# Load and split each adapter's weights once per adapter instead of once per four-sequence unit, with a visit table, conditional splits and parity branches on the tensor engine

A Trainium2 kernel in raw Bass, reviewed for correctness before it was run.

## The reference

~~~python
import numpy as np
import jax
import jax.numpy as jnp
def _softmax(x, axis=-1):
    return jax.nn.softmax(x, axis=axis)
def _gelu(x):
    return jax.nn.gelu(x, approximate=True)
def _silu(x):
    return jax.nn.silu(x)
def _sigmoid(x):
    return jax.nn.sigmoid(x)
def _layernorm(x, axis=-1, eps=1e-05):
    m = jnp.mean(x, axis=axis, keepdims=True)
    v = jnp.var(x, axis=axis, keepdims=True)
    return (x - m) / jnp.sqrt(v + eps)
def _scatter_add(tgt, idx, src, axis=0):
    return tgt.at[idx].add(src)
def _segment_sum(src, seg, n):
    return jax.ops.segment_sum(src, seg, n)
kernel_name = 'mk_cond_resid_d2_seqx_r8_b74d69'
def setup_inputs(seed: int=0):
    np.random.seed(seed)
    _w = jnp.asarray
    def _rec_inputs():
        import jax
        import jax.numpy as jnp
        _rk = jax.random.key(seed)
        x = -7.109e-05 + 0.9999 * jax.random.normal(jax.random.fold_in(_rk, 1), (64, 32, 512), jnp.float32)
        _lenS = 32 - jax.random.randint(jax.random.fold_in(_rk, 7), (64,), 0, max(1, 32 // 4) + 1, jnp.int32)
        _lenS2 = 32 - jax.random.randint(jax.random.fold_in(_rk, 8), (64,), 0, max(1, 32 // 4) + 1, jnp.int32)
        itok_B_0_15 = jax.random.randint(jax.random.fold_in(_rk, 11), (64,), 0, 16, jnp.int32)
        itok_B_0_23 = jax.random.randint(jax.random.fold_in(_rk, 12), (64,), 0, 24, jnp.int32)
        return (x, itok_B_0_15, itok_B_0_23)
    x, itok_B_0_15, itok_B_0_23 = _rec_inputs()
    def _L0_cond_setup():
        import jax, jax.numpy as jnp
        import numpy as np
        MAX_LORAS = 16
        IN, OUT = (512, 512)
        B, S = (8, 256)
        key = jax.random.key(seed)
        k1, k2, k3 = jax.random.split(key, 3)
        x = jax.random.normal(k1, (B, S, IN), dtype=jnp.float32)
        adapter_ids = jax.random.randint(k2, (B,), 0, MAX_LORAS)
        weight = jax.random.normal(k3, (MAX_LORAS, OUT, IN), dtype=jnp.float32) * 0.02
        return {'x': x, 'adapter_ids': adapter_ids, 'weight': weight}
    _L0_cond_all = _L0_cond_setup()
    _L0_cond_in = {k: v for k, v in _L0_cond_all.items() if k in ('weight',)}
    del _L0_cond_all
    def _L1_cond_setup():
        import jax, jax.numpy as jnp
        import numpy as np
        R = 16
        ALPHA = 32
        SCALING = ALPHA / R
        SLOTS = 32
        IN_F = 512
        OUT_F = 512
        B, T = (8, 128)
        key = jax.random.key(seed)
        k1, k2, k3, k4, k5, k6 = jax.random.split(key, 6)
        x = jax.random.normal(k1, (B, T, IN_F), dtype=jnp.float32)
        adapter_mapping = jax.random.randint(k2, (B,), 0, SLOTS, dtype=jnp.int32)
        W = jax.random.normal(k3, (OUT_F, IN_F), dtype=jnp.float32) * 0.02
        b = jax.random.normal(k4, (OUT_F,), dtype=jnp.float32) * 0.02
        lora_As = jax.random.normal(k5, (SLOTS, IN_F, R), dtype=jnp.float32) * 0.02
        lora_Bs = jax.random.normal(k6, (SLOTS, R, OUT_F), dtype=jnp.float32) * 0.02
        return {'x': x, 'adapter_mapping': adapter_mapping, 'W': W, 'b': b, 'lora_As': lora_As, 'lora_Bs': lora_Bs}
    _L1_cond_all = _L1_cond_setup()
    _L1_cond_in = {k: v for k, v in _L1_cond_all.items() if k in ('W', 'b', 'lora_As', 'lora_Bs')}
    del _L1_cond_all
    return {'x': x, 'itok_B_0_15': itok_B_0_15, 'itok_B_0_23': itok_B_0_23, 'L0_cond_weight': _L0_cond_in['weight'], 'L1_cond_W': _L1_cond_in['W'], 'L1_cond_b': _L1_cond_in['b'], 'L1_cond_lora_As': _L1_cond_in['lora_As'], 'L1_cond_lora_Bs': _L1_cond_in['lora_Bs']}
def reference(x, itok_B_0_15, itok_B_0_23, L0_cond_weight, L1_cond_W, L1_cond_b, L1_cond_lora_As, L1_cond_lora_Bs):
    import jax
    import jax.numpy as jnp
    def _L0_cond_ref(x, adapter_ids, weight):
        import jax, jax.numpy as jnp
        import numpy as np
        MAX_LORAS = 16
        IN, OUT = (512, 512)
        B, S = (8, 256)
        w = weight[adapter_ids]
        return jnp.einsum('bsi,boi->bso', x, w)
    def _L1_cond_ref(x, adapter_mapping, W, b, lora_As, lora_Bs):
        import jax, jax.numpy as jnp
        import numpy as np
        R = 16
        ALPHA = 32
        SCALING = ALPHA / R
        SLOTS = 32
        IN_F = 512
        OUT_F = 512
        B, T = (8, 128)
        base_out = jnp.einsum('bti,oi->bto', x, W) + b
        A = lora_As[adapter_mapping]
        Bm = lora_Bs[adapter_mapping]
        lora_h = jnp.einsum('bti,bir->btr', x, A)
        lora_out = jnp.einsum('btr,bro->bto', lora_h, Bm)
        return base_out + lora_out * SCALING
    x = x + _L0_cond_ref(x, itok_B_0_15, L0_cond_weight)
    x = x + _L1_cond_ref(x, itok_B_0_23, L1_cond_W, L1_cond_b, L1_cond_lora_As, L1_cond_lora_Bs)
    return x
_drawn_inputs = setup_inputs
def setup_inputs(seed=0):
    import zlib
    import numpy as np
    out = dict(_drawn_inputs(seed))
    spreads = {}
    factors = {'L1_cond_b': 3.658}
    for name, (base, spread) in spreads.items():
        noise = np.random.default_rng([zlib.crc32(name.encode()), seed]).standard_normal(out[name].shape)
        drawn = base * np.exp(spread * noise) if base else spread * noise
        out[name] = jnp.asarray(drawn.astype(out[name].dtype))
    for name, factor in factors.items():
        out[name] = (out[name] * factor).astype(out[name].dtype)
    return out
~~~

## The kernel before

This version passed the check below.

~~~python
import concourse.bass as bass
from concourse import mybir
from contextlib import ExitStack
B, T, D = 64, 32, 512
NA, SLOTS, R = 16, 32, 16
SCALING = 2.0
P = 128
C = D // P
G = P // T
MAXU = NA + (B - NA) // G
TABU = MAXU + 3
NSLOT = G * TABU
TILES = B // G
PAIRS = TILES // 2
NW = 4
RANKS = B + G
LT, IOTA, K4, B32, P32, P16, ODD, EVEN, ONE, MASK, IDENT = 0, 64, 192, 208, 240, 241, 242, 243, 244, 308, 564
NCONST = IDENT + P
PLAN_ONEHOT, PLAN_ALL = 2, 20
T_ADAPTER, T_RANK, T_COUNT, T_FIRST = 0, 32, 64, 65
def two_adapter_layers(nc, x, meta, weights, w1, bias, lora_a, lora_b, consts, out):
    f32, f32r, i32 = mybir.dt.float32, mybir.dt.float32r, mybir.dt.int32
    ALU, ACT, AX = mybir.AluOpType, mybir.ActivationFunctionType, mybir.AxisListType
    ctx = ExitStack()
    with ctx:
        def sb(name, shape, dt=f32):
            return ctx.enter_context(nc.sbuf_tensor(name, shape, dt))
        def bank(name):
            return ctx.enter_context(nc.psum_tensor(name, [P, 512], f32))
        def sem(name):
            return ctx.enter_context(nc.semaphore(name))
        cst = sb("cst", [P, NCONST])
        ident = cst[:, IDENT:IDENT + P]
        mt = sb("mt", [B, 66], i32)
        mf = sb("mf", [B, 66])
        same = sb("same", [B, B])
        within = sb("within", [B, 1])
        onehot = sb("onehot", [B, NA])
        below = sb("below", [B, NA])
        count = sb("count", [B, NA])
        fours = sb("fours", [B, NA, NA])
        units_of = sb("units_of", [B, NA])
        prod = sb("prod", [B, 2, NA])
        before = sb("before", [B, 2])
        n_units = sb("n_units", [B, 1])
        first = sb("first", [1, 1])
        slot_rank = sb("slot_rank", [B, 2])
        rank_m = sb("rank_m", [B, 1])
        place = sb("place", [B, NSLOT + B])
        m16 = sb("m16", [B, 32])
        table = sb("table", [1, 96], i32)
        rows = sb("rows", [P, TABU + TILES], i32)
        odd_part = sb("odd_part", [P, PAIRS])
        even_part = sb("even_part", [P, PAIRS])
        lora_rows = sb("lora_rows", [P, PAIRS], i32)
        w_raw = sb("w_raw", [P, NW, C, D])
        w_hi = sb("w_hi", [P, 2, C, D], f32r)
        w_lo = sb("w_lo", [P, 2, C, D], f32r)
        w1_raw = sb("w1_raw", [P, C, D])
        w1_hi = sb("w1_hi", [P, C, D], f32r)
        w1_lo = sb("w1_lo", [P, C, D], f32r)
        x_tok = sb("x_tok", [P, 4, D])
        xT_hi = sb("xT_hi", [P, 2, D], f32r)
        xT_lo = sb("xT_lo", [P, 2, D], f32r)
        y_tok = sb("y_tok", [P, 2, D])
        x1T = sb("x1T", [P, C, RANKS * T])
        x1_hi = sb("x1_hi", [P, 2, C, 2 * P], f32r)
        x1_lo = sb("x1_lo", [P, 2, C, 2 * P], f32r)
        a_raw = sb("a_raw", [P, 2, D])
        b_raw = sb("b_raw", [P, 2, D])
        a_hi = sb("a_hi", [P, D], f32r)
        a_lo = sb("a_lo", [P, D], f32r)
        b_hi = sb("b_hi", [P, D], f32r)
        b_lo = sb("b_lo", [P, D], f32r)
        h_own = sb("h_own", [P, 2 * P])
        h_hi = sb("h_hi", [P, 2 * P], f32r)
        h_lo = sb("h_lo", [P, 2 * P], f32r)
        bias_sb = sb("bias_sb", [P, D])
        o_tok = sb("o_tok", [P, 4, D])
        Y = [bank("Y0"), bank("Y1")]
        YT = [bank("YT0"), bank("YT1")]
        XT = [bank("XT0"), bank("XT1")]
        Hb = bank("Hb")
        S = bank("S")
        counts_ps = S[0:B, 0:NA]
        table_ps = S[0:1, 32:32 + 96]
        rows_ps = S[:, 128:128 + TABU + TILES]
        lora_ps = Hb[:, 0:2 * PAIRS]
        s_cst, s_ident, s_meta = sem("s_cst"), sem("s_ident"), sem("s_meta")
        s_w1, s_bias = sem("s_w1"), sem("s_bias")
        w_in = [sem(f"w_in{k}") for k in range(NW)]
        x_in = [sem(f"x_in{k}") for k in range(4)]
        a_in = [sem(f"a_in{k}") for k in range(2)]
        b_in = [sem(f"b_in{k}") for k in range(2)]
        o_out = [sem(f"o_out{k}") for k in range(4)]
        s_plan = sem("s_plan")
        first_ready = sem("first_ready")
        counts_ready = sem("counts_ready")
        tables_ps_ready = sem("tables_ps_ready")
        table_ready = sem("table_ready")
        lora_rows_ready = sem("lora_rows_ready")
        x_turned, x_hi_ready, x_lo_ready = sem("x_turned"), sem("x_hi_ready"), sem("x_lo_ready")
        w_hi_ready = sem("w_hi_ready")
        w_lo01_ready, w_lo2_ready, w_lo3_ready = sem("w_lo01_ready"), sem("w_lo2_ready"), sem("w_lo3_ready")
        mm_half, mm_done, y_ready, y_turned, x1_ready = sem("mm_half"), sem("mm_done"), sem("y_ready"), sem("y_turned"), sem("x1_ready")
        w1_diag, w1_hi_ready, w1_lo_ready = sem("w1_diag"), sem("w1_hi_ready"), sem("w1_lo_ready")
        x1_hi_ready, x1_lo_ready = sem("x1_hi_ready"), sem("x1_lo_ready")
        a_turned, a_hi_ready, a_lo_ready = sem("a_turned"), sem("a_hi_ready"), sem("a_lo_ready")
        b_hi_ready, b_lo_ready = sem("b_hi_ready"), sem("b_lo_ready")
        h_done, h_own_ready, h_hi_ready, h_lo_ready = sem("h_done"), sem("h_own_ready"), sem("h_hi_ready"), sem("h_lo_ready")
        tile_done, o_free = sem("tile_done"), sem("o_free")
        o_ready = [sem("o_ready0"), sem("o_ready1")]
        row_at = sb("row_at", [P, 4], i32)
        row_copied, row_seen = sem("row_copied"), sem("row_seen")
        block = ctx.enter_context(nc.Block())
        def all_units(eng, unit, after_first=None):
            n = eng.value_load(table[0:1, T_COUNT:T_COUNT + 1], min_val=NA, max_val=MAXU)
            ran = eng.alloc_register(f"ran_{eng.engine.name}")
            last_k = eng.alloc_register(f"last_k_{eng.engine.name}")
            unit(0, 0)
            if after_first:
                after_first()
            unit(1, 1)
            with eng.Fori(2, n, 4) as v:
                unit(v, 2)
                unit(v + 1, 3)
                eng.reg_mov(ran, v + 2)
                eng.reg_mov(last_k, 2)
                with eng.If(v + 2 < n):
                    unit(v + 2, 0)
                    unit(v + 3, 1)
                    eng.reg_mov(ran, v + 4)
                    eng.reg_mov(last_k, 0)
            return eng.snap(ran, min_val=NA, max_val=MAXU), eng.snap(last_k, min_val=0, max_val=2)
        def all_pairs(eng, pair):
            with eng.Fori(0, PAIRS // 2 - 1) as half:
                g = 2 * half
                pair(g, 0, False)
                pair(g + 1, 1, False)
            pair(PAIRS - 2, 0, False)
            pair(PAIRS - 1, 1, True)
        @block.sync
        def _(sp):
            sp.dma_start(mt[:, :], meta).then_inc(s_meta, 16)
            sp.dma_start(cst[:, MASK:NCONST], consts[:, MASK:NCONST]).then_inc(s_ident, 16)
            sp.dma_start(w1_raw[:, :, :], w1).then_inc(s_w1, 16)
            def adapter_in(u, k, column):
                a = sp.value_load(table[0:1, bass.ds(column, 1)], min_val=0, max_val=NA - 1)
                if not isinstance(u, int):
                    sp.wait_ge(w_lo2_ready, u - 2)
                    sp.wait_ge(w_lo3_ready, u - 2)
                sp.dma_start(w_raw[:, k, :, :], weights[bass.ds(a, 1), :, :, :]).then_inc(w_in[k], 16)
            sp.wait_ge(first_ready, 1)
            adapter_in(0, 0, T_FIRST)
            sp.wait_ge(table_ready, 4)
            n = sp.value_load(table[0:1, T_COUNT:T_COUNT + 1], min_val=NA, max_val=MAXU)
            for u in range(1, 4):
                adapter_in(u, u, T_ADAPTER + u)
            with sp.Fori(4, n, 4) as v:
                adapter_in(v, 0, T_ADAPTER + v)
                adapter_in(v + 1, 1, T_ADAPTER + v + 1)
                with sp.If(v + 2 < n):
                    adapter_in(v + 2, 2, T_ADAPTER + v + 2)
                    adapter_in(v + 3, 3, T_ADAPTER + v + 3)
            sp.dma_start(bias_sb[:, :], bias).then_inc(s_bias, 16)
        @block.gpsimd
        def _(pool):
            def gather_x(u, k):
                if not isinstance(u, int) or u >= 4:
                    pool.wait_ge(y_ready, u - 3)
                if isinstance(u, int):
                    at = rows[:, u:u + 1]
                else:
                    pool.tensor_copy(row_at[:, k:k + 1], rows[:, bass.ds(u, 1)]).then_inc(row_copied, 1)
                    pool.wait_ge(row_copied, u - 3)
                    pool.sem_inc(row_seen, 1)
                    at = row_at[:, k:k + 1]
                pool.indirect_dma_start(x_tok[:, k, :], None, x, bass.IndirectOffsetOnAxis(ap=at, axis=0))\
                    .then_inc(x_in[k], 16)
            def gather_lora(g):
                for raw, rows_of, landed in ((a_raw, lora_a, a_in), (b_raw, lora_b, b_in)):
                    pool.indirect_dma_start(raw[:, g % 2, :], None, rows_of,
                                            bass.IndirectOffsetOnAxis(ap=lora_rows[:, g:g + 1], axis=0))\
                        .then_inc(landed[g % 2], 16)
            pool.sem_inc(o_free, 4)
            pool.sem_inc(row_copied, 1)
            pool.wait_ge(s_w1, 16)
            pool.wait_ge(s_ident, 16)
            for c in range(C):
                block_c = w1_raw[:, c, P * c:P * c + P]
                pool.tensor_tensor(block_c, block_c, ident, ALU.add).then_inc(w1_diag, 1)
            pool.wait_ge(table_ready, 1)
            for u in range(3):
                gather_x(u, u)
            pool.wait_ge(table_ready, 4)
            def unit(u, k):
                q = k % 2
                pool.wait_ge(w_hi_ready, 2 * u + 2)
                pool.tensor_tensor(w_lo[:, q, 3, :], w_raw[:, k, 3, :], w_hi[:, q, 3, :], ALU.subtract)\
                    .then_inc(w_lo3_ready, 1)
                gather_x(u + 3, (k + 3) % 4)
            n = pool.value_load(table[0:1, T_COUNT:T_COUNT + 1], min_val=NA, max_val=MAXU)
            unit(0, 0)
            unit(1, 1)
            pool.wait_ge(lora_rows_ready, 1)
            gather_lora(0)
            with pool.Fori(2, n, 4) as v:
                unit(v, 2)
                unit(v + 1, 3)
                with pool.If(v + 2 < n):
                    unit(v + 2, 0)
                    unit(v + 3, 1)
            gather_lora(1)
            for g in range(PAIRS):
                if g + 2 < PAIRS:
                    pool.wait_ge(a_turned, g + 1)
                    pool.wait_ge(b_hi_ready, g + 1)
                    pool.wait_ge(b_lo_ready, g + 1)
                    gather_lora(g + 2)
                for s in range(2):
                    t = 2 * g + s
                    pool.wait_ge(o_ready[s], g + 2)
                    pool.indirect_dma_start(out, bass.IndirectOffsetOnAxis(ap=rows[:, TABU + t:TABU + t + 1], axis=0),
                                            o_tok[:, t % 4, :], None).then_inc(o_out[t % 4], 16)
                    if t >= 2:
                        pool.wait_ge(o_out[(t - 2) % 4], 16 * ((t - 2) // 4 + 1))
                        pool.sem_inc(o_free, 1)
            for k in range(4):
                pool.wait_ge(o_out[k], 16 * TILES // 4)
        @block.scalar
        def _(act):
            act.dma_start(cst[:, 0:MASK], consts[:, 0:MASK]).then_inc(s_cst, 16)
            act.sem_inc(x1_ready, 1)
            act.wait_ge(w1_diag, C)
            act.activation(w1_hi[:, :, :], w1_raw[:, :, :], ACT.Copy).then_inc(w1_hi_ready, 1)
            def take_x1(u, k):
                r = act.value_load(table[0:1, bass.ds(T_RANK + u, 1)], min_val=0, max_val=B)
                act.wait_ge(y_turned, u + 1)
                act.wait_ge(x1_ready, u + 1)
                act.activation(x1T[:, :, bass.ds(T * r, P)], YT[k % 2][:, :].rearrange("p (c t) -> p c t", c=C),
                               ACT.Copy).then_inc(x1_ready, 1)
            def unit(u, k):
                q = k % 2
                act.wait_ge(w_in[k], 4 * (u - k) + 16)
                late = k >= 2 or not isinstance(u, int)
                if late:
                    act.wait_ge(mm_half, u - 1)
                act.activation(w_hi[:, q, 0:2, :], w_raw[:, k, 0:2, :], ACT.Copy).then_inc(w_hi_ready, 1)
                if late:
                    act.wait_ge(mm_done, u - 1)
                act.activation(w_hi[:, q, 2:4, :], w_raw[:, k, 2:4, :], ACT.Copy).then_inc(w_hi_ready, 1)
                act.wait_ge(x_turned, u + 1)
                act.activation(xT_hi[:, q, :], XT[q][:, :], ACT.Copy).then_inc(x_hi_ready, 1)
                if not isinstance(u, int):
                    take_x1(u - 2, k)
            act.wait_ge(table_ready, 4)
            n, _ = all_units(act, unit)
            def round_a(g):
                act.wait_ge(a_turned, g + 1)
                act.wait_ge(h_done, g + 1)
                act.activation(a_hi[:, :], S[:, :], ACT.Copy).then_inc(a_hi_ready, 1)
            def round_b(g, k):
                act.wait_ge(b_in[k], 8 * (g - k) + 16)
                act.wait_ge(tile_done, 2 * g + 1)
                act.activation(b_hi[:, :], b_raw[:, k, :], ACT.Copy).then_inc(b_hi_ready, 1)
            act.wait_ge(x1_ready, n - 1)
            act.activation(x1_hi[:, 0, :, :], x1T[:, :, 0:2 * P], ACT.Copy).then_inc(x1_hi_ready, 1)
            take_x1(n - 2, 0)
            round_b(0, 0)
            round_a(0)
            take_x1(n - 1, 1)
            act.wait_ge(x1_ready, n + 1)
            def pair(g, k, last):
                act.wait_ge(tile_done, 2 * g + 1)
                if not last:
                    act.activation(x1_hi[:, 1 - k, :, :], x1T[:, :, bass.ds(2 * P * (g + 1), 2 * P)], ACT.Copy)\
                        .then_inc(x1_hi_ready, 1)
                act.wait_ge(h_own_ready, g + 1)
                act.activation(h_hi[:, :], h_own[:, :], ACT.Copy).then_inc(h_hi_ready, 1)
                if not last:
                    round_a(g + 1)
                    round_b(g + 1, 1 - k)
            all_pairs(act, pair)
        @block.tensor
        def _(pe):
            pe.sem_inc(tile_done, 1)
            pe.sem_inc(h_done, 1)
            pe.wait_ge(s_cst, 16)
            pe.wait_ge(s_ident, 16)
            pe.wait_ge(s_plan, PLAN_ONEHOT)
            pe.matmul(counts_ps, cst[0:B, ONE:ONE + B], onehot[:, :], start=True, stop=True).then_inc(counts_ready, 1)
            pe.wait_ge(s_plan, PLAN_ALL)
            pe.matmul(table_ps[:, T_ADAPTER:T_ADAPTER + TABU], mf[:, 64:65], place[:, 0:NSLOT:G], start=True, stop=True)
            pe.matmul(table_ps[:, T_RANK:T_RANK + TABU], rank_m[:, :], place[:, 0:NSLOT:G], start=True, stop=True)
            for j in range(G):
                mm = pe.matmul(rows_ps[T * j:T * j + T, :], cst[0:B, B32:B32 + T], place[:, j:NSLOT + B:G],
                               start=True, stop=True)
            mm.then_inc(tables_ps_ready, 1)
            for j in range(G):
                for e in range(2):
                    mm = pe.matmul(lora_ps[T * j:T * j + T, PAIRS * e:PAIRS * (e + 1)], m16[:, :],
                                   place[:, NSLOT + 2 * j + e:NSLOT + B:8], start=True, stop=True)
            mm.then_inc(tables_ps_ready, 1)
            def turn_x(u, k):
                pe.wait_ge(x_in[k], 4 * (u - k) + 16)
                if k >= 2 or not isinstance(u, int):
                    pe.wait_ge(x_lo_ready, u - 1)
                for c in range(C):
                    mm = pe.transpose(XT[k % 2][:, P * c:P * c + P], x_tok[:, k, P * c:P * c + P], ident)
                mm.then_inc(x_turned, 1)
            def turn_y(u, k):
                q = k % 2
                pe.wait_ge(y_ready, u + 1)
                if k >= 2 or not isinstance(u, int):
                    pe.wait_ge(x1_ready, u)
                for c in range(C):
                    mm = pe.transpose(YT[q][:, P * c:P * c + P], y_tok[:, q, P * c:P * c + P], ident)
                mm.then_inc(y_turned, 1)
            def unit(u, k):
                q = k % 2
                for c in range(C):
                    if c == 0:
                        pe.wait_ge(x_lo_ready, u + 1)
                        pe.wait_ge(w_lo01_ready, u + 1)
                    if c == 1:
                        turn_x(u + 1, (k + 1) % 4)
                    if c == 2:
                        if not (isinstance(u, int) and u == 0):
                            turn_y(u - 1, (k - 1) % 4)
                        pe.wait_ge(w_lo2_ready, u + 1)
                    if c == 3:
                        pe.wait_ge(w_lo3_ready, u + 1)
                    xc = slice(P * c, P * c + P)
                    pe.matmul(Y[q][:, :], xT_hi[:, q, xc], w_hi[:, q, c, :], start=(c == 0), stop=False)
                    pe.matmul(Y[q][:, :], xT_hi[:, q, xc], w_lo[:, q, c, :], start=False, stop=False)
                    mm = pe.matmul(Y[q][:, :], xT_lo[:, q, xc], w_hi[:, q, c, :], start=False, stop=(c == C - 1))
                    if c == 1:
                        mm.then_inc(mm_half, 1)
                mm.then_inc(mm_done, 1)
            def turn_a(g, k):
                pe.wait_ge(a_in[k], 8 * (g - k) + 16)
                for c in range(C):
                    mm = pe.transpose(S[:, P * c:P * c + P], a_raw[:, k, P * c:P * c + P], ident)
                mm.then_inc(a_turned, 1)
            turn_x(0, 0)
            n, _ = all_units(pe, unit)
            pe.wait_ge(lora_rows_ready, 1)
            turn_a(0, 0)
            turn_y(n - 1, 1)
            pe.wait_ge(w1_lo_ready, 1)
            def base(s, k, chunks):
                ts = slice(P * s, P * s + P)
                for c in chunks:
                    pe.matmul(Y[s][:, :], x1_hi[:, k, c, ts], w1_hi[:, c, :], start=(c == 0), stop=False)
                    pe.matmul(Y[s][:, :], x1_hi[:, k, c, ts], w1_lo[:, c, :], start=False, stop=False)
                    pe.matmul(Y[s][:, :], x1_lo[:, k, c, ts], w1_hi[:, c, :], start=False, stop=False)
            def adapted(s):
                ts = slice(P * s, P * s + P)
                pe.matmul(Y[s][:, :], h_hi[:, ts], b_hi[:, :], start=False, stop=False)
                pe.matmul(Y[s][:, :], h_hi[:, ts], b_lo[:, :], start=False, stop=False)
                pe.matmul(Y[s][:, :], h_lo[:, ts], b_hi[:, :], start=False, stop=True).then_inc(tile_done, 1)
            def pair(g, k, last):
                pe.wait_ge(x1_lo_ready, g + 1)
                pe.wait_ge(o_ready[0], g + 1)
                base(0, k, range(C))
                pe.wait_ge(a_lo_ready, g + 2)
                for c in range(C):
                    ac = slice(P * c, P * c + P)
                    pe.matmul(Hb[:, 0:2 * P], a_hi[:, ac], x1_hi[:, k, c, :], start=(c == 0), stop=False)
                    pe.matmul(Hb[:, 0:2 * P], a_hi[:, ac], x1_lo[:, k, c, :], start=False, stop=False)
                    mm = pe.matmul(Hb[:, 0:2 * P], a_lo[:, ac], x1_hi[:, k, c, :], start=False, stop=(c == C - 1))
                mm.then_inc(h_done, 1)
                if not last:
                    turn_a(g + 1, 1 - k)
                pe.wait_ge(o_ready[1], g + 1)
                base(1, k, range(C - 1))
                pe.wait_ge(h_lo_ready, g + 2)
                pe.wait_ge(b_lo_ready, g + 1)
                adapted(0)
                base(1, k, range(C - 1, C))
                adapted(1)
            all_pairs(pe, pair)
        @block.vector
        def _(dve):
            steps = [0]
            def step(ins):
                steps[0] += 1
                ins.then_inc(s_plan, 1)
            def settle():
                dve.wait_ge(s_plan, steps[0])
            for credited in (a_lo_ready, h_lo_ready, o_ready[0], o_ready[1]):
                dve.sem_inc(credited, 1)
            iota = cst[0:B, IOTA:IOTA + P]
            dve.wait_ge(s_meta, 16)
            step(dve.tensor_copy(mf[:, :], mt[:, :]))
            settle()
            dve.wait_ge(s_cst, 16)
            step(dve.tensor_scalar(onehot[:, :], iota[:, 0:NA], mf[:, 64:65], None, ALU.is_equal))
            assert steps[0] == PLAN_ONEHOT
            step(dve.tensor_reduce(first[:, :], mf[0:1, 0:B], AX.X, ALU.min))
            step(dve.scalar_tensor_tensor(same[:, :], mf[:, 0:B], mf[:, 64:65], cst[0:B, LT:LT + B],
                                          ALU.is_equal, ALU.mult))
            step(dve.tensor_scalar(below[:, :], iota[:, 0:NA], mf[:, 64:65], None, ALU.is_lt))
            settle()
            dve.tensor_copy(table[:, T_FIRST:T_FIRST + 1], first[:, :]).then_inc(first_ready, 1)
            dve.wait_ge(counts_ready, 1)
            step(dve.tensor_copy(count[:, :], counts_ps))
            settle()
            step(dve.tensor_tensor(fours[:, :, :], count[:, :].unsqueeze(2).to_broadcast([B, NA, NA]),
                                   cst[0:B, K4:K4 + NA].unsqueeze(1).to_broadcast([B, NA, NA]), ALU.is_gt))
            step(dve.tensor_reduce(within[:, :], same[:, :], AX.X, ALU.add))
            step(dve.tensor_tensor(prod[:, 1, :], count[:, :], below[:, :], ALU.mult))
            settle()
            step(dve.tensor_reduce(units_of[:, :], fours[:, :, :], AX.X, ALU.add))
            settle()
            step(dve.tensor_tensor(prod[:, 0, :], units_of[:, :], below[:, :], ALU.mult))
            step(dve.tensor_reduce(n_units[:, :], units_of[:, :], AX.X, ALU.add))
            settle()
            step(dve.tensor_reduce(before[:, :], prod[:, :, :], AX.X, ALU.add))
            step(dve.tensor_copy(table[:, T_COUNT:T_COUNT + 1], n_units[0:1, :]))
            settle()
            step(dve.scalar_tensor_tensor(slot_rank[:, 0:1], before[:, 0:1], float(G), within[:, :], ALU.mult, ALU.add))
            step(dve.tensor_tensor(slot_rank[:, 1:2], before[:, 1:2], within[:, :], ALU.add))
            settle()
            step(dve.tensor_scalar(place[:, 0:NSLOT], iota[:, 0:NSLOT], slot_rank[:, 0:1], None, ALU.is_equal))
            step(dve.tensor_scalar(place[:, NSLOT:NSLOT + B], iota[:, 0:B], slot_rank[:, 1:2], None, ALU.is_equal))
            step(dve.tensor_scalar(rank_m[:, :], slot_rank[:, 1:2], float(-B), None, ALU.add))
            step(dve.tensor_scalar(m16[:, :], cst[0:B, ONE:ONE + 32], mf[:, 65:66], float(R), ALU.mult, ALU.mult))
            assert steps[0] == PLAN_ALL
            dve.wait_ge(tables_ps_ready, 1)
            dve.tensor_scalar(rows[:, :], rows_ps, cst[:, P32:P32 + 1], None, ALU.add).then_inc(table_ready, 1)
            dve.tensor_copy(table[:, T_ADAPTER:T_ADAPTER + TABU], table_ps[:, T_ADAPTER:T_ADAPTER + TABU])\
                .then_inc(table_ready, 1)
            dve.tensor_scalar(table[:, T_RANK:T_RANK + TABU], table_ps[:, T_RANK:T_RANK + TABU], float(B), None,
                              ALU.add).then_inc(table_ready, 2)
            dve.wait_ge(tables_ps_ready, 2)
            dve.tensor_scalar(odd_part[:, :], lora_ps[:, PAIRS:2 * PAIRS], cst[:, ODD:ODD + 1], cst[:, P16:P16 + 1],
                              ALU.mult, ALU.add).then_inc(s_plan, 1)
            dve.tensor_scalar(even_part[:, :], lora_ps[:, 0:PAIRS], cst[:, EVEN:EVEN + 1], None, ALU.mult)\
                .then_inc(s_plan, 1)
            dve.wait_ge(s_plan, PLAN_ALL + 2)
            dve.tensor_tensor(lora_rows[:, :], even_part[:, :], odd_part[:, :], ALU.add).then_inc(lora_rows_ready, 1)
            def add_x(u, q, x_of_u):
                dve.wait_ge(mm_done, u + 1)
                dve.tensor_tensor(y_tok[:, q, :], Y[q][:, :], x_of_u, ALU.add).then_inc(y_ready, 1)
            def unit(u, k):
                q = k % 2
                if not isinstance(u, int):
                    add_x(u - 2, q, x_tok[:, (k - 2) % 4, :])
                dve.wait_ge(w_hi_ready, 2 * u + 1)
                dve.tensor_tensor(w_lo[:, q, 0:2, :], w_raw[:, k, 0:2, :], w_hi[:, q, 0:2, :], ALU.subtract)\
                    .then_inc(w_lo01_ready, 1)
                dve.wait_ge(x_hi_ready, u + 1)
                dve.tensor_tensor(xT_lo[:, q, :], XT[q][:, :], xT_hi[:, q, :], ALU.subtract).then_inc(x_lo_ready, 1)
                dve.wait_ge(w_hi_ready, 2 * u + 2)
                dve.tensor_tensor(w_lo[:, q, 2, :], w_raw[:, k, 2, :], w_hi[:, q, 2, :], ALU.subtract)\
                    .then_inc(w_lo2_ready, 1)
            def split_w1():
                dve.wait_ge(w1_hi_ready, 1)
                dve.tensor_tensor(w1_lo[:, :, :], w1_raw[:, :, :], w1_hi[:, :, :], ALU.subtract).then_inc(w1_lo_ready, 1)
            n, k = all_units(dve, unit, after_first=split_w1)
            x_flat = x_tok[:, :, :].rearrange("p k d -> p (k d)")
            add_x(n - 2, 0, x_flat[:, bass.ds(D * k, D)])
            dve.wait_ge(x1_hi_ready, 1)
            dve.tensor_tensor(x1_lo[:, 0, :, :], x1T[:, :, 0:2 * P], x1_hi[:, 0, :, :], ALU.subtract).then_inc(x1_lo_ready, 1)
            dve.wait_ge(b_hi_ready, 1)
            dve.tensor_tensor(b_lo[:, :], b_raw[:, 0, :], b_hi[:, :], ALU.subtract).then_inc(b_lo_ready, 1)
            add_x(n - 1, 1, x_flat[:, bass.ds(D * (k + 1), D)])
            dve.wait_ge(a_hi_ready, 1)
            dve.tensor_tensor(a_lo[:, :], S[:, :], a_hi[:, :], ALU.subtract).then_inc(a_lo_ready, 1)
            dve.wait_ge(s_bias, 16)
            def pair(g, k, last):
                if not last:
                    dve.wait_ge(x1_hi_ready, g + 2)
                    dve.tensor_tensor(x1_lo[:, 1 - k, :, :], x1T[:, :, bass.ds(2 * P * (g + 1), 2 * P)],
                                      x1_hi[:, 1 - k, :, :], ALU.subtract).then_inc(x1_lo_ready, 1)
                dve.wait_ge(h_done, g + 2)
                dve.wait_ge(h_lo_ready, g + 1)
                dve.tensor_tensor(h_own[:, :], Hb[:, 0:2 * P], cst[:, MASK:MASK + 2 * P], ALU.mult).then_inc(h_own_ready, 1)
                dve.wait_ge(h_hi_ready, g + 1)
                dve.tensor_tensor(h_lo[:, :], h_own[:, :], h_hi[:, :], ALU.subtract).then_inc(h_lo_ready, 1)
                if not last:
                    dve.wait_ge(a_hi_ready, g + 2)
                    dve.tensor_tensor(a_lo[:, :], S[:, :], a_hi[:, :], ALU.subtract).then_inc(a_lo_ready, 1)
                for s in range(2):
                    slot = 2 * k + s
                    dve.wait_ge(tile_done, 2 * g + s + 2)
                    dve.wait_ge(o_free, 2 * g + s + 1)
                    dve.tensor_tensor(o_tok[:, slot, :], Y[s][:, :], bias_sb[:, :], ALU.add).then_inc(o_ready[s], 1)
                if not last:
                    dve.wait_ge(b_hi_ready, g + 2)
                    dve.tensor_tensor(b_lo[:, :], b_raw[:, 1 - k, :], b_hi[:, :], ALU.subtract).then_inc(b_lo_ready, 1)
            all_pairs(dve, pair)
def constants():
    import numpy as np
    p = np.arange(P)
    c = np.zeros((P, NCONST), np.float32)
    b = np.arange(B)
    c[:B, LT:LT + B] = b[None, :] < b[:, None]
    c[:, IOTA:IOTA + P] = p[None, :]
    c[:, K4:K4 + NA] = G * np.arange(NA)
    c[:, B32:B32 + T] = T * p[:, None]
    c[:, P32], c[:, P16] = p % T, p % R
    c[:, ODD], c[:, EVEN] = p // R % 2, 1 - p // R % 2
    c[:, ONE:ONE + B] = 1
    c[:, MASK:MASK + 2 * P] = SCALING * (p[:, None] // R == np.arange(2 * P)[None, :] // T)
    c[:, IDENT:IDENT + P] = np.eye(P)
    return c
def kernel(x, itok_B_0_15, itok_B_0_23, L0_cond_weight, L1_cond_W, L1_cond_b, L1_cond_lora_As, L1_cond_lora_Bs):
    import numpy as np
    import concourse.bacc as bacc
    from concourse.bass_utils import run_bass_kernel_spmd
    ids, ms = np.asarray(itok_B_0_15), np.asarray(itok_B_0_23)
    turned = np.asarray(L0_cond_weight).transpose(0, 2, 1).reshape(NA, C, P, D).transpose(0, 2, 1, 3)
    arrays = {
        "x": np.ascontiguousarray(x).reshape(B * T, D),
        "meta": np.concatenate([np.broadcast_to(ids[None, :], (B, B)), ids[:, None], ms[:, None]], axis=1),
        "weights": turned,
        "w1": np.asarray(L1_cond_W).T.reshape(C, P, D).transpose(1, 0, 2),
        "bias": np.broadcast_to(np.asarray(L1_cond_b)[None, :], (P, D)),
        "lora_a": np.asarray(L1_cond_lora_As).transpose(0, 2, 1).reshape(SLOTS * R, D),
        "lora_b": np.asarray(L1_cond_lora_Bs).reshape(SLOTS * R, D),
        "consts": constants(),
    }
    arrays = {k: np.ascontiguousarray(v) for k, v in arrays.items()}
    nc = bacc.Bacc("TRN2", target_bir_lowering=False, num_devices=1)
    args = [nc.dram_tensor(k, v.shape, mybir.dt.from_np(v.dtype), kind="ExternalInput").ap() for k, v in arrays.items()]
    out = nc.dram_tensor("out", (B * T, D), mybir.dt.float32, kind="ExternalOutput").ap()
    two_adapter_layers(nc, *args, out)
    r = run_bass_kernel_spmd(nc, [arrays], core_ids=[0])
    return r.results[0]["out"].reshape(B, T, D)
~~~

## The change

Sequences are grouped into units of four that share an adapter, and the earlier version fetched and split the 512x512 weight for every unit. This version plans "visits", one per adapter in use. Sync fetches each visit's weight once into a ring of four, and scalar, vector and gpsimd split it into hi and lo halves only when a unit's visit number exceeds the last one seen. The tensor engine picks the hi/lo half by the parity of the visit number. A few dummy matmuls keep the tensor engine's clock up before the main loop.

~~~diff
--- before.py
+++ after.py
@@ -15,10 +15,11 @@
 NW = 4
 RANKS = B + G
 LT, IOTA, K4, B32, P32, P16, ODD, EVEN, ONE, MASK, IDENT = 0, 64, 192, 208, 240, 241, 242, 243, 244, 308, 564
 NCONST = IDENT + P
-PLAN_ONEHOT, PLAN_ALL = 2, 20
-T_ADAPTER, T_RANK, T_COUNT, T_FIRST = 0, 32, 64, 65
+PLAN_ONEHOT, PLAN_ALL = 2, 24
+T_VISIT, T_RANK, T_ADAPTER, T_UNITS, T_VISITS, T_FIRST = 0, 32, 64, 88, 89, 90
+NV = 20
 def two_adapter_layers(nc, x, meta, weights, w1, bias, lora_a, lora_b, consts, out):
     f32, f32r, i32 = mybir.dt.float32, mybir.dt.float32r, mybir.dt.int32
     ALU, ACT, AX = mybir.AluOpType, mybir.ActivationFunctionType, mybir.AxisListType
     ctx = ExitStack()
@@ -39,10 +40,14 @@
         below = sb("below", [B, NA])
         count = sb("count", [B, NA])
         fours = sb("fours", [B, NA, NA])
         units_of = sb("units_of", [B, NA])
-        prod = sb("prod", [B, 2, NA])
-        before = sb("before", [B, 2])
+        used = sb("used", [B, NA])
+        prod = sb("prod", [B, 3, NA])
+        before = sb("before", [B, 3])
+        of_visit = sb("of_visit", [B, NV])
+        leads = sb("leads", [B, 1])
+        n_visits = sb("n_visits", [B, 1])
         n_units = sb("n_units", [B, 1])
         first = sb("first", [1, 1])
         slot_rank = sb("slot_rank", [B, 2])
         rank_m = sb("rank_m", [B, 1])
@@ -99,10 +104,11 @@
         tables_ps_ready = sem("tables_ps_ready")
         table_ready = sem("table_ready")
         lora_rows_ready = sem("lora_rows_ready")
         x_turned, x_hi_ready, x_lo_ready = sem("x_turned"), sem("x_hi_ready"), sem("x_lo_ready")
-        w_hi_ready = sem("w_hi_ready")
-        w_lo01_ready, w_lo2_ready, w_lo3_ready = sem("w_lo01_ready"), sem("w_lo2_ready"), sem("w_lo3_ready")
+        w_here = sem("w_here")
+        w_hi01_ready, w_hi23_ready = sem("w_hi01_ready"), sem("w_hi23_ready")
+        w_lo01_ready, w_lo23_ready = sem("w_lo01_ready"), sem("w_lo23_ready")
         mm_half, mm_done, y_ready, y_turned, x1_ready = sem("mm_half"), sem("mm_done"), sem("y_ready"), sem("y_turned"), sem("x1_ready")
         w1_diag, w1_hi_ready, w1_lo_ready = sem("w1_diag"), sem("w1_hi_ready"), sem("w1_lo_ready")
         x1_hi_ready, x1_lo_ready = sem("x1_hi_ready"), sem("x1_lo_ready")
         a_turned, a_hi_ready, a_lo_ready = sem("a_turned"), sem("a_hi_ready"), sem("a_lo_ready")
@@ -113,9 +119,9 @@
         row_at = sb("row_at", [P, 4], i32)
         row_copied, row_seen = sem("row_copied"), sem("row_seen")
         block = ctx.enter_context(nc.Block())
         def all_units(eng, unit, after_first=None):
-            n = eng.value_load(table[0:1, T_COUNT:T_COUNT + 1], min_val=NA, max_val=MAXU)
+            n = eng.value_load(table[0:1, T_UNITS:T_UNITS + 1], min_val=NA, max_val=MAXU)
             ran = eng.alloc_register(f"ran_{eng.engine.name}")
             last_k = eng.alloc_register(f"last_k_{eng.engine.name}")
             unit(0, 0)
             if after_first:
@@ -131,8 +137,20 @@
                     unit(v + 3, 1)
                     eng.reg_mov(ran, v + 4)
                     eng.reg_mov(last_k, 0)
             return eng.snap(ran, min_val=NA, max_val=MAXU), eng.snap(last_k, min_val=0, max_val=2)
+        raw_flat = w_raw[:, :, :, :].rearrange("p n c d -> p (n c d)")
+        hi_flat = w_hi[:, :, :, :].rearrange("p n c d -> p (n c d)")
+        lo_flat = w_lo[:, :, :, :].rearrange("p n c d -> p (n c d)")
+        def if_new(eng, u, last, split):
+            if isinstance(u, int) and u == 0:
+                split(1, 0, 0)
+                eng.reg_mov(last, 1)
+                return
+            seen = eng.value_load(table[0:1, bass.ds(T_VISIT + u, 1)], min_val=1, max_val=NA)
+            with eng.If(seen > eng.snap(last, min_val=1, max_val=NA)):
+                split(seen, C * D * ((seen + (NW - 1)) & (NW - 1)), C * D * ((seen + 1) & 1))
+            eng.reg_mov(last, seen)
         def all_pairs(eng, pair):
             with eng.Fori(0, PAIRS // 2 - 1) as half:
                 g = 2 * half
                 pair(g, 0, False)
@@ -143,26 +161,43 @@
         def _(sp):
             sp.dma_start(mt[:, :], meta).then_inc(s_meta, 16)
             sp.dma_start(cst[:, MASK:NCONST], consts[:, MASK:NCONST]).then_inc(s_ident, 16)
             sp.dma_start(w1_raw[:, :, :], w1).then_inc(s_w1, 16)
-            def adapter_in(u, k, column):
+            def adapter_in(j, k, column):
                 a = sp.value_load(table[0:1, bass.ds(column, 1)], min_val=0, max_val=NA - 1)
-                if not isinstance(u, int):
-                    sp.wait_ge(w_lo2_ready, u - 2)
-                    sp.wait_ge(w_lo3_ready, u - 2)
+                if not isinstance(j, int):
+                    sp.wait_ge(w_lo01_ready, j - 2)
+                    sp.wait_ge(w_lo23_ready, j - 2)
                 sp.dma_start(w_raw[:, k, :, :], weights[bass.ds(a, 1), :, :, :]).then_inc(w_in[k], 16)
+            def report(j, k):
+                sp.wait_ge(w_in[k], 4 * (j - k) + 16)
+                sp.sem_inc(w_here, 1)
             sp.wait_ge(first_ready, 1)
             adapter_in(0, 0, T_FIRST)
-            sp.wait_ge(table_ready, 4)
-            n = sp.value_load(table[0:1, T_COUNT:T_COUNT + 1], min_val=NA, max_val=MAXU)
-            for u in range(1, 4):
-                adapter_in(u, u, T_ADAPTER + u)
+            sp.wait_ge(table_ready, 6)
+            n = sp.value_load(table[0:1, T_VISITS:T_VISITS + 1], min_val=1, max_val=NA)
+            for j in range(1, NW):
+                adapter_in(j, j, T_ADAPTER + j)
+                report(j - 1, j - 1)
+            issued1, issued3 = sp.alloc_register("issued1"), sp.alloc_register("issued3")
+            sp.reg_mov(issued1, 16)
+            sp.reg_mov(issued3, 16)
             with sp.Fori(4, n, 4) as v:
                 adapter_in(v, 0, T_ADAPTER + v)
+                report(v - 1, 3)
                 adapter_in(v + 1, 1, T_ADAPTER + v + 1)
+                report(v, 0)
+                sp.reg_mov(issued1, 4 * v + 16)
                 with sp.If(v + 2 < n):
                     adapter_in(v + 2, 2, T_ADAPTER + v + 2)
+                    report(v + 1, 1)
                     adapter_in(v + 3, 3, T_ADAPTER + v + 3)
+                    report(v + 2, 2)
+                    sp.reg_mov(issued3, 4 * v + 16)
+            all1, all3 = sp.snap(issued1), sp.snap(issued3)
+            sp.wait_ge(w_in[1], all1)
+            sp.wait_ge(w_in[3], all3)
+            sp.sem_inc(w_here, 1)
             sp.dma_start(bias_sb[:, :], bias).then_inc(s_bias, 16)
         @block.gpsimd
         def _(pool):
             def gather_x(u, k):
@@ -191,16 +226,18 @@
                 pool.tensor_tensor(block_c, block_c, ident, ALU.add).then_inc(w1_diag, 1)
             pool.wait_ge(table_ready, 1)
             for u in range(3):
                 gather_x(u, u)
-            pool.wait_ge(table_ready, 4)
+            pool.wait_ge(table_ready, 6)
+            last = pool.alloc_register("last_visit_pool")
+            def split(seen, raw, half):
+                pool.wait_ge(w_hi23_ready, seen)
+                pool.tensor_tensor(lo_flat[:, bass.ds(half + 2 * D, 2 * D)], raw_flat[:, bass.ds(raw + 2 * D, 2 * D)],
+                                   hi_flat[:, bass.ds(half + 2 * D, 2 * D)], ALU.subtract).then_inc(w_lo23_ready, 1)
             def unit(u, k):
-                q = k % 2
-                pool.wait_ge(w_hi_ready, 2 * u + 2)
-                pool.tensor_tensor(w_lo[:, q, 3, :], w_raw[:, k, 3, :], w_hi[:, q, 3, :], ALU.subtract)\
-                    .then_inc(w_lo3_ready, 1)
+                if_new(pool, u, last, split)
                 gather_x(u + 3, (k + 3) % 4)
-            n = pool.value_load(table[0:1, T_COUNT:T_COUNT + 1], min_val=NA, max_val=MAXU)
+            n = pool.value_load(table[0:1, T_UNITS:T_UNITS + 1], min_val=NA, max_val=MAXU)
             unit(0, 0)
             unit(1, 1)
             pool.wait_ge(lora_rows_ready, 1)
             gather_lora(0)
@@ -238,23 +275,30 @@
                 act.wait_ge(y_turned, u + 1)
                 act.wait_ge(x1_ready, u + 1)
                 act.activation(x1T[:, :, bass.ds(T * r, P)], YT[k % 2][:, :].rearrange("p (c t) -> p c t", c=C),
                                ACT.Copy).then_inc(x1_ready, 1)
+            last = act.alloc_register("last_visit_act")
             def unit(u, k):
                 q = k % 2
-                act.wait_ge(w_in[k], 4 * (u - k) + 16)
                 late = k >= 2 or not isinstance(u, int)
-                if late:
-                    act.wait_ge(mm_half, u - 1)
-                act.activation(w_hi[:, q, 0:2, :], w_raw[:, k, 0:2, :], ACT.Copy).then_inc(w_hi_ready, 1)
+                def split(seen, raw, half):
+                    act.wait_ge(w_here, seen)
+                    if late:
+                        act.wait_ge(mm_half, u - 1)
+                    act.activation(hi_flat[:, bass.ds(half, 2 * D)], raw_flat[:, bass.ds(raw, 2 * D)], ACT.Copy)\
+                        .then_inc(w_hi01_ready, 1)
+                    if late:
+                        act.wait_ge(mm_done, u - 1)
+                    act.activation(hi_flat[:, bass.ds(half + 2 * D, 2 * D)], raw_flat[:, bass.ds(raw + 2 * D, 2 * D)],
+                                   ACT.Copy).then_inc(w_hi23_ready, 1)
+                if_new(act, u, last, split)
                 if late:
                     act.wait_ge(mm_done, u - 1)
-                act.activation(w_hi[:, q, 2:4, :], w_raw[:, k, 2:4, :], ACT.Copy).then_inc(w_hi_ready, 1)
                 act.wait_ge(x_turned, u + 1)
                 act.activation(xT_hi[:, q, :], XT[q][:, :], ACT.Copy).then_inc(x_hi_ready, 1)
                 if not isinstance(u, int):
                     take_x1(u - 2, k)
-            act.wait_ge(table_ready, 4)
+            act.wait_ge(table_ready, 6)
             n, _ = all_units(act, unit)
             def round_a(g):
                 act.wait_ge(a_turned, g + 1)
                 act.wait_ge(h_done, g + 1)
@@ -289,9 +333,10 @@
             pe.wait_ge(s_ident, 16)
             pe.wait_ge(s_plan, PLAN_ONEHOT)
             pe.matmul(counts_ps, cst[0:B, ONE:ONE + B], onehot[:, :], start=True, stop=True).then_inc(counts_ready, 1)
             pe.wait_ge(s_plan, PLAN_ALL)
-            pe.matmul(table_ps[:, T_ADAPTER:T_ADAPTER + TABU], mf[:, 64:65], place[:, 0:NSLOT:G], start=True, stop=True)
+            pe.matmul(table_ps[:, T_VISIT:T_VISIT + TABU], before[:, 2:3], place[:, 0:NSLOT:G], start=True, stop=True)
+            pe.matmul(table_ps[:, T_ADAPTER:T_ADAPTER + NV], mf[:, 64:65], of_visit[:, :], start=True, stop=True)
             pe.matmul(table_ps[:, T_RANK:T_RANK + TABU], rank_m[:, :], place[:, 0:NSLOT:G], start=True, stop=True)
             for j in range(G):
                 mm = pe.matmul(rows_ps[T * j:T * j + T, :], cst[0:B, B32:B32 + T], place[:, j:NSLOT + B:G],
                                start=True, stop=True)
@@ -315,35 +360,48 @@
                     pe.wait_ge(x1_ready, u)
                 for c in range(C):
                     mm = pe.transpose(YT[q][:, P * c:P * c + P], y_tok[:, q, P * c:P * c + P], ident)
                 mm.then_inc(y_turned, 1)
-            def unit(u, k):
+            def products(u, k, seen, half):
                 q = k % 2
                 for c in range(C):
                     if c == 0:
+                        pe.wait_ge(w_lo01_ready, seen)
                         pe.wait_ge(x_lo_ready, u + 1)
-                        pe.wait_ge(w_lo01_ready, u + 1)
                     if c == 1:
                         turn_x(u + 1, (k + 1) % 4)
                     if c == 2:
                         if not (isinstance(u, int) and u == 0):
                             turn_y(u - 1, (k - 1) % 4)
-                        pe.wait_ge(w_lo2_ready, u + 1)
-                    if c == 3:
-                        pe.wait_ge(w_lo3_ready, u + 1)
+                        pe.wait_ge(w_lo23_ready, seen)
                     xc = slice(P * c, P * c + P)
-                    pe.matmul(Y[q][:, :], xT_hi[:, q, xc], w_hi[:, q, c, :], start=(c == 0), stop=False)
-                    pe.matmul(Y[q][:, :], xT_hi[:, q, xc], w_lo[:, q, c, :], start=False, stop=False)
-                    mm = pe.matmul(Y[q][:, :], xT_lo[:, q, xc], w_hi[:, q, c, :], start=False, stop=(c == C - 1))
+                    pe.matmul(Y[q][:, :], xT_hi[:, q, xc], w_hi[:, half, c, :], start=(c == 0), stop=False)
+                    pe.matmul(Y[q][:, :], xT_hi[:, q, xc], w_lo[:, half, c, :], start=False, stop=False)
+                    mm = pe.matmul(Y[q][:, :], xT_lo[:, q, xc], w_hi[:, half, c, :], start=False, stop=(c == C - 1))
                     if c == 1:
                         mm.then_inc(mm_half, 1)
                 mm.then_inc(mm_done, 1)
+            def unit(u, k):
+                if isinstance(u, int) and u == 0:
+                    products(u, k, 1, 0)
+                    return
+                seen = pe.value_load(table[0:1, bass.ds(T_VISIT + u, 1)], min_val=1, max_val=NA)
+                with pe.If((seen & 1) > 0):
+                    products(u, k, seen, 0)
+                with pe.Else():
+                    products(u, k, seen, 1)
             def turn_a(g, k):
                 pe.wait_ge(a_in[k], 8 * (g - k) + 16)
                 for c in range(C):
                     mm = pe.transpose(S[:, P * c:P * c + P], a_raw[:, k, P * c:P * c + P], ident)
                 mm.then_inc(a_turned, 1)
+            def keep_warm(times):
+                for _ in range(times):
+                    pe.matmul(XT[1][:, :], ident, cst[:, 0:512], start=True, stop=True)
+            keep_warm(2)
             turn_x(0, 0)
+            keep_warm(1)
+            pe.wait_ge(table_ready, 6)
             n, _ = all_units(pe, unit)
             pe.wait_ge(lora_rows_ready, 1)
             turn_a(0, 0)
             turn_y(n - 1, 1)
@@ -409,31 +467,38 @@
             step(dve.tensor_tensor(fours[:, :, :], count[:, :].unsqueeze(2).to_broadcast([B, NA, NA]),
                                    cst[0:B, K4:K4 + NA].unsqueeze(1).to_broadcast([B, NA, NA]), ALU.is_gt))
             step(dve.tensor_reduce(within[:, :], same[:, :], AX.X, ALU.add))
             step(dve.tensor_tensor(prod[:, 1, :], count[:, :], below[:, :], ALU.mult))
+            step(dve.tensor_scalar(used[:, :], count[:, :], 0.0, None, ALU.is_gt))
             settle()
             step(dve.tensor_reduce(units_of[:, :], fours[:, :, :], AX.X, ALU.add))
             settle()
             step(dve.tensor_tensor(prod[:, 0, :], units_of[:, :], below[:, :], ALU.mult))
+            step(dve.tensor_tensor(prod[:, 2, :], used[:, :], below[:, :], ALU.mult))
+            step(dve.tensor_reduce(n_visits[:, :], used[:, :], AX.X, ALU.add))
             step(dve.tensor_reduce(n_units[:, :], units_of[:, :], AX.X, ALU.add))
             settle()
             step(dve.tensor_reduce(before[:, :], prod[:, :, :], AX.X, ALU.add))
-            step(dve.tensor_copy(table[:, T_COUNT:T_COUNT + 1], n_units[0:1, :]))
+            step(dve.tensor_scalar(leads[:, :], within[:, :], 0.0, None, ALU.is_equal))
             settle()
             step(dve.scalar_tensor_tensor(slot_rank[:, 0:1], before[:, 0:1], float(G), within[:, :], ALU.mult, ALU.add))
             step(dve.tensor_tensor(slot_rank[:, 1:2], before[:, 1:2], within[:, :], ALU.add))
             settle()
             step(dve.tensor_scalar(place[:, 0:NSLOT], iota[:, 0:NSLOT], slot_rank[:, 0:1], None, ALU.is_equal))
             step(dve.tensor_scalar(place[:, NSLOT:NSLOT + B], iota[:, 0:B], slot_rank[:, 1:2], None, ALU.is_equal))
             step(dve.tensor_scalar(rank_m[:, :], slot_rank[:, 1:2], float(-B), None, ALU.add))
+            step(dve.tensor_scalar(of_visit[:, :], iota[:, 0:NV], before[:, 2:3], leads[:, :], ALU.is_equal, ALU.mult))
             step(dve.tensor_scalar(m16[:, :], cst[0:B, ONE:ONE + 32], mf[:, 65:66], float(R), ALU.mult, ALU.mult))
             assert steps[0] == PLAN_ALL
             dve.wait_ge(tables_ps_ready, 1)
             dve.tensor_scalar(rows[:, :], rows_ps, cst[:, P32:P32 + 1], None, ALU.add).then_inc(table_ready, 1)
-            dve.tensor_copy(table[:, T_ADAPTER:T_ADAPTER + TABU], table_ps[:, T_ADAPTER:T_ADAPTER + TABU])\
-                .then_inc(table_ready, 1)
+            dve.tensor_copy(table[:, T_ADAPTER:T_ADAPTER + NV], table_ps[:, T_ADAPTER:T_ADAPTER + NV]).then_inc(table_ready, 1)
+            dve.tensor_scalar(table[:, T_VISIT:T_VISIT + TABU], table_ps[:, T_VISIT:T_VISIT + TABU], 1.0, None,
+                              ALU.add).then_inc(table_ready, 1)
+            dve.tensor_copy(table[:, T_UNITS:T_UNITS + 1], n_units[0:1, :]).then_inc(table_ready, 1)
+            dve.tensor_copy(table[:, T_VISITS:T_VISITS + 1], n_visits[0:1, :]).then_inc(table_ready, 1)
             dve.tensor_scalar(table[:, T_RANK:T_RANK + TABU], table_ps[:, T_RANK:T_RANK + TABU], float(B), None,
-                              ALU.add).then_inc(table_ready, 2)
+                              ALU.add).then_inc(table_ready, 1)
             dve.wait_ge(tables_ps_ready, 2)
             dve.tensor_scalar(odd_part[:, :], lora_ps[:, PAIRS:2 * PAIRS], cst[:, ODD:ODD + 1], cst[:, P16:P16 + 1],
                               ALU.mult, ALU.add).then_inc(s_plan, 1)
             dve.tensor_scalar(even_part[:, :], lora_ps[:, 0:PAIRS], cst[:, EVEN:EVEN + 1], None, ALU.mult)\
@@ -442,20 +507,20 @@
             dve.tensor_tensor(lora_rows[:, :], even_part[:, :], odd_part[:, :], ALU.add).then_inc(lora_rows_ready, 1)
             def add_x(u, q, x_of_u):
                 dve.wait_ge(mm_done, u + 1)
                 dve.tensor_tensor(y_tok[:, q, :], Y[q][:, :], x_of_u, ALU.add).then_inc(y_ready, 1)
+            last = dve.alloc_register("last_visit_dve")
+            def split(seen, raw, half):
+                dve.wait_ge(w_hi01_ready, seen)
+                dve.tensor_tensor(lo_flat[:, bass.ds(half, 2 * D)], raw_flat[:, bass.ds(raw, 2 * D)],
+                                  hi_flat[:, bass.ds(half, 2 * D)], ALU.subtract).then_inc(w_lo01_ready, 1)
             def unit(u, k):
                 q = k % 2
                 if not isinstance(u, int):
                     add_x(u - 2, q, x_tok[:, (k - 2) % 4, :])
-                dve.wait_ge(w_hi_ready, 2 * u + 1)
-                dve.tensor_tensor(w_lo[:, q, 0:2, :], w_raw[:, k, 0:2, :], w_hi[:, q, 0:2, :], ALU.subtract)\
-                    .then_inc(w_lo01_ready, 1)
+                if_new(dve, u, last, split)
                 dve.wait_ge(x_hi_ready, u + 1)
                 dve.tensor_tensor(xT_lo[:, q, :], XT[q][:, :], xT_hi[:, q, :], ALU.subtract).then_inc(x_lo_ready, 1)
-                dve.wait_ge(w_hi_ready, 2 * u + 2)
-                dve.tensor_tensor(w_lo[:, q, 2, :], w_raw[:, k, 2, :], w_hi[:, q, 2, :], ALU.subtract)\
-                    .then_inc(w_lo2_ready, 1)
             def split_w1():
                 dve.wait_ge(w1_hi_ready, 1)
                 dve.tensor_tensor(w1_lo[:, :, :], w1_raw[:, :, :], w1_hi[:, :, :], ALU.subtract).then_inc(w1_lo_ready, 1)
             n, k = all_units(dve, unit, after_first=split_w1)
~~~

## The check

The check is the build for the chip, then a run in the instruction-level simulator with its race detector on. The run must end, and the outputs must be finite and agree with the reference within bounds. The ways it can end:

A. it passes
B. a data race: two accesses to the same memory (SBUF, PSUM or DRAM) that nothing orders, a PSUM bank conflict among them
C. a semaphore race: a wait that different increments can meet, or an increment or clear that is not ordered with a wait and can change what the wait sees
D. deadlock or hang: instructions wait on each other for ever, whether the build finds the cycle, the simulator stops, or the run times out
E. NaN or inf turns up in an output or on the way
F. wrong values: finite, but they differ from the reference by more than the check allows
G. a read of memory that was never written or still holds another tile's data, or an access out of bounds
H. the build refuses the kernel: no space, an operand or instruction that the hardware rules do not allow, or a check of the builder such as low-precision accumulation
I. the chip stops the program with an error

## The review, before the run

**Plan and table.** The `step` calls count to 24, which matches `PLAN_ALL`. `used`, `prod[:, 2, :]`, `leads` and `of_visit` each sit behind a `settle()` covering their inputs. The columns are disjoint: visits 0..30, ranks 32..62, adapters 64..83, then 88, 89, 90. `table_ready` gets six increments of 1, and sync, gpsimd, scalar and tensor wait for 6. Visit 0 is the smallest id in use, which agrees with `T_FIRST`. An empty slot yields visit 0 + 1 = 1, inside `min_val=1`. With `NV = 20`, padded adapter columns are written.

**Weight ring.** Visit j uses slot j % 4, and `(seen + 3) & 3` gives the same slot. Reuse waits for both lo semaphores at j-2, stricter than the j-3 needed. Scalar's reads precede the lo increments, since vector and gpsimd wait on `w_hi01_ready` and `w_hi23_ready`.

**`w_here`.** Reports run in order, one visit behind the loads.
- For 16 visits the loop reports 3..6, 7..10 and 11..14, and the final increment makes 16.
- For 15, visit 14 is reported after the spare load 15, which needs only lo >= 13.
- For 14 the inner `If` is skipped, and `issued1` = 4*12+16 = 64 covers visit 13.
- Splitting visit `seen` needs loads whose waits reach only lo >= seen-2, so there is no cycle. Each `w_in[k]` has one DMA in flight.

**hi/lo halves.** A new visit at unit u replaces the half of two visits ago. The visit between them owns at least unit u-1, so the old half's last reader is at most unit u-2. `act.wait_ge(mm_half, u - 1)` and `act.wait_ge(mm_done, u - 1)` cover it. Vector and gpsimd inherit this through the hi semaphores. The tensor engine sees hi through `w_lo01_ready` and `w_lo23_ready`. Unit 1 does not wait, but it can only write the fresh half 1.

**Odd unit count.** The padding unit has `seen` = 1, causes no split, and reads half 0, whose last write was already waited on. Its finite result goes to rank 64 and is dropped. It is the last unit, so resetting `last` to 1 does no harm.

**Other buffers.** The unconditional `mm_done, u - 1` wait still protects `xT_hi`. `turn_x`, `turn_y`, `add_x` and `gather_x` keep their counts, and each parity branch increments `mm_half` and `mm_done` exactly once. In unit u, `turn_y(u-1)` needs vector's unit u+1 `add_x`, which precedes that unit's split, so nothing cycles.

**`keep_warm`.** It reads `cst` after both constant DMAs and writes only `XT[1]`, which has no reader before `turn_x(1)` overwrites it. The 512 fp32 columns fill exactly one bank.

**Bounds.** `half` is at most 2048, so its last slice ends at 4096. `raw` is at most 6144, so it ends at 8192. `T_VISIT + u` reaches 27. SBUF grows by a few hundred bytes per partition.

**Numerics.** The same three-product split is used, and the planning integers are small and exact.

**Least trusted place.** Vector writes `table[:, T_UNITS:T_UNITS + 1]` with only a `table_ready` increment, and never waits on `table_ready` before `all_units` loads that column. The old count was settled through `s_plan`. What orders it is `dve.wait_ge(s_plan, PLAN_ALL + 2)`, met by `odd_part` and `even_part`, which follow the write on the same in-order engine. The Trainium skill's VectorE page reports that a semaphore or one intervening op removes the same-engine stale read, and here both are present. Later `T_VISIT` loads are also ordered through scalar's `table_ready` wait and `w_hi01_ready`. A detector that did not treat vector completion as in order would flag the `T_UNITS` load.

**Build risk.** `pe.Else()`, `&` on register values, unbounded `sp.snap(issued1)` and three register-addressed operands in one `tensor_tensor` are all new here.

A 0.68, B 0.11, C 0.02, D 0.04, E 0.01, F 0.03, G 0.02, H 0.08, I 0.01

Forecast: A

## The result

The version passed the check.

## An earlier try

An earlier version of this change failed with a data race:

~~~text
RaceCondition: Single-core race (core 0)
READ(table) without proper synchronization with prior op WRITE(table) which is DVE instruction #29, but this READ is only synchronized with DVE instructions through #26.
Prior Instruction I-2138 : DVE TensorCopy out=[dt.int32@table_set+88:[[96, 1], [1, 1]]] in=[dt.float32@n_units_set:[[1, 1], [1, 1]]]  update:S[table_ready]++1
Current Instruction I-1385 :  PE TensorLoad out=[R[PE_tmp_load_table_1384]] in=[dt.int32@table_set+88:[[96, 1], [1, 1]]] 
~~~

From that version to this one:

~~~diff
--- before.py
+++ after.py
@@ -193,8 +193,9 @@
                     adapter_in(v + 3, 3, T_ADAPTER + v + 3)
                     report(v + 2, 2)
                     sp.reg_mov(issued3, 4 * v + 16)
-            sp.wait_ge(w_in[1], sp.snap(issued1))
-            sp.wait_ge(w_in[3], sp.snap(issued3))
+            all1, all3 = sp.snap(issued1), sp.snap(issued3)
+            sp.wait_ge(w_in[1], all1)
+            sp.wait_ge(w_in[3], all3)
             sp.sem_inc(w_here, 1)
             sp.dma_start(bias_sb[:, :], bias).then_inc(s_bias, 16)
         @block.gpsimd
@@ -399,6 +400,7 @@
             keep_warm(2)
             turn_x(0, 0)
             keep_warm(1)
+            pe.wait_ge(table_ready, 6)
             n, _ = all_units(pe, unit)
             pe.wait_ge(lora_rows_ready, 1)
             turn_a(0, 0)
~~~

## Why

**The unit count.** In the version before, tensor loaded the count after `pe.wait_ge(s_plan, PLAN_ALL)`, and the write of `T_COUNT` was one of the counted plan steps. The change writes `table[:, T_UNITS:T_UNITS + 1]` after the last plan step, with only a `table_ready` increment, so that wait no longer covers it.

The earlier try shows what follows. Its race is between vector's TensorCopy at `table_set+88`, which is `T_UNITS`, and tensor's load of the same word. Counting vector's compute instructions from 1, the 24 plan steps plus the copy to `T_FIRST` make 25. The write of `rows` is #26, and the `T_UNITS` copy is #29.

Tensor reached #26 indirectly. gpsimd does `pool.wait_ge(table_ready, 1)`, then gathers x, and `turn_x(0, 0)` waits on `x_in`. Vector's instructions from #27 on, the count's #29 among them, were left uncovered. `pe.wait_ge(table_ready, 6)` before `all_units` closes this, and it covers tensor's later `T_VISIT` loads too. It cannot cycle, because what vector's six increments need from tensor is `counts_ready` and `tables_ps_ready` at 1, and tensor supplies both earlier in its code.

**Vector's own load.** Vector never waits on `table_ready`. `dve.wait_ge(s_plan, PLAN_ALL + 2)` is met by `odd_part` and `even_part`, #32 and #33 in the same count, both after #29. The tool's wording "through #26" fits a detector that takes an engine's instructions as ordered up to a point, and this load passed.

**Weight ring.** Visit j overwrites the slot of visit j-4, which is free once both lo semaphores reach j-3. `sp.wait_ge(w_lo01_ready, j - 2)` and its `w_lo23_ready` twin ask for one more. Before load j, sync has reported visits 0 to j-2, so `w_here` is j-1 and, with three or more visits in use, the wait can be met. By the code, a wait for j would hang: it needs visit j-1 split, and that visit is reported only after load j is issued (not run).

**Reports at the end.** With 16 visits, the three reports before the loop, four in each of three trips and the final increment make 16. With 14, the inner `If` is skipped on the last trip. `issued1` is then 4*12+16 = 64, which covers visit 13, and `w_here` ends at 14. A fixed final wait could ask for a load never issued (not run).

**hi/lo halves.** A visit that begins at unit u replaces a half last read by unit u-2 at the latest, since the visit between owns at least unit u-1. Scalar's `mm_half` and `mm_done` waits for `u - 1` cover exactly units through u-2. Vector and gpsimd write lo only after the matching hi semaphore.

**Conditional code.** Both tensor branches trace the same `products`, so `mm_half`, `mm_done`, `x_turned` and `y_turned` advance once per unit on either path. Scalar's unconditional `mm_done` wait before writing `xT_hi` stays outside the `If`. Inside it, units without a split would lean on `act.wait_ge(x_turned, u + 1)` alone, whose transposes follow unit u-2's products in tensor's program order (not run).

**Warm-up.** `keep_warm` writes only `XT[1]`, before `turn_x(1)` fills it, and reads `cst` after both constant loads.

**Not settled.** The same step also moved `sp.snap(issued1)` and `sp.snap(issued3)` out of the `wait_ge` calls. The printed race does not concern them, so no run shows whether that move was needed. The visit count and unit parity of the tested inputs are not shown either, so the other tail cases rest on the code alone.

## On a chip

The pass says nothing about whether the chip's sequencers see vector's freshly written `table` words under the same ordering the detector credits; the Trainium skill's "VectorE: DVE Perf Modes" page warns that the drain does not make a same-engine read-after-write safe but that a semaphore does, and it does not measure register loads. The speed gained from fewer weight loads and from `keep_warm` is also open, and nothing shown measures it.

## The review in hindsight

The forecast of A was right. The deciding step was noticing where the count had moved: "The old count was settled through `s_plan`", together with "sync, gpsimd, scalar and tensor wait for 6". The earlier try failed on that very column, on tensor, for want of that wait. The ring counts, including the 14- and 15-visit tails, were worked with numbers and hold.

One real flaw lies in the support for the least trusted place. The VectorE page's measurements concern compute ops that read an earlier op's output on the same engine. The review applied them to a register load of `table`, which the page does not measure. The wait on `PLAN_ALL + 2` was the firm part of that argument. The review also listed tensor's new wait only in passing, though it is the one wait that replaced a cover the old code had through `PLAN_ALL`.

## What to carry to other kernels

When a write moves from one semaphore to another, list every engine that reads the bytes and find for each the wait that covers the new position. A reader that was safe only through the old semaphore can become a race, as tensor's load of `T_UNITS` did. An indirect chain covers at most the writes up to the instruction that carries the increment it starts from: here the gather of x brought tensor to #26, while the count was #29.
